# A change to a kernel

A Trainium2 kernel in Tile for eight cores. Each change is traced through the code before it is run; then its result is given, and at the end why.

## The inputs

From the reference program:

~~~python
kernel_name = 'mk_audio_tower_d1_tok_audfeat1024_r4_910d22'
~~~

The reference program's inputs, by name, type and shape, before any split over the cores:

~~~text
x: bfloat16 [32, 250, 256]
L0_tok_ln_gamma: bfloat16 [512]
L0_tok_ln_beta: bfloat16 [512]
L0_tok_W: bfloat16 [256, 512]
L0_tok_b: bfloat16 [256]
L0_attn_W_q: bfloat16 [256, 256]
L0_attn_W_k: bfloat16 [256, 256]
L0_attn_W_v: bfloat16 [256, 256]
L0_attn_b_q: bfloat16 [256]
L0_attn_b_k: bfloat16 [256]
L0_attn_b_v: bfloat16 [256]
L0_ffn_shared_up: bfloat16 [1024, 256]
L0_ffn_shared_gate: bfloat16 [1024, 256]
L0_ffn_shared_down: bfloat16 [256, 1024]
L0_ffn_routed_up: bfloat16 [7, 1024, 256]
L0_ffn_routed_gate: bfloat16 [7, 1024, 256]
L0_ffn_routed_down: bfloat16 [7, 256, 1024]
L0_ffn_router_w: bfloat16 [7, 256]
~~~

## The kernel

This version passes the check below.

~~~python
from concourse import bass, mybir
from concourse.dve_ops import TENSOR_TENSOR_REDUCE
from concourse.masks import make_identity
F32 = mybir.dt.float32
BF = mybir.dt.bfloat16
F16 = mybir.dt.float16
I32 = mybir.dt.int32
ACT = mybir.ActivationFunctionType
ALU = mybir.AluOpType
AX = mybir.AxisListType
CORES = ("core_a", "core_b", "hbm")
NB, T, D, FI, E, DFF = 4, 125, 256, 512, 7, 1024
TOK = NB * T
SL = 2 * TOK
GROUP = [list(range(8))]
GROUPS = [[7], [0, 1], [2, 3, 4], [5, 6]]
def input_shard_spec():
    return {
        "x": (CORES, None, None),
        "L0_ffn_shared_gate": (CORES, None),
        "L0_ffn_shared_up": (CORES, None),
        "L0_ffn_shared_down": (None, CORES),
        "L0_ffn_routed_gate": (None, CORES, None),
        "L0_ffn_routed_up": (None, CORES, None),
        "L0_ffn_routed_down": (None, None, CORES),
    }
def two(ap):
    return ap.rearrange("p (j t) -> p j t", j=2)
def kernel(tc, ins, outs):
    nc = tc.nc
    with (
        tc.sbuf_pool(name="const", bufs=1) as cp,
        tc.sbuf_pool(name="work", bufs=2) as wp,
        tc.psum_pool(name="psum", bufs=1) as pp,
    ):
        k = Kernel(tc, nc, ins, outs[0], cp, wp, pp)
        with tc.manual_schedule(engines={nc.tensor.engine, nc.scalar.engine, nc.vector.engine}):
            with tc.sbuf_pool(name="early", bufs=1) as ep:
                k.front(ep)
                k.gather()
            with tc.sbuf_pool(name="late", bufs=1, reuse_waits="tile") as lp:
                k.ffn(lp)
class Kernel:
    def __init__(self, tc, nc, ins, out, cp, wp, pp):
        self.tc, self.nc, self.ins, self.out = tc, nc, ins, out
        self.cp, self.wp, self.pp = cp, wp, pp
    def bank(self, shape, dt, tag="g"):
        return self.pp.tile(shape, dt, name=tag, tag=tag, bufs=4 if tag == "g" else 2)
    def front(self, ep):
        nc, ins, cp, wp, tc = self.nc, self.ins, self.cp, self.wp, self.tc
        zero = ep.tile([128, 512], BF, name="zero")
        nc.vector.memset(zero[:], 0.0)
        xt = ep.tile([T, NB, FI], BF, name="xt")
        wtok = ep.tile([128, 2, FI], BF, name="wtok")
        for b in range(NB):
            nc.sync.dma_start(out=xt[:, b, :], in_=ins["x"][b].rearrange("(t r) c -> t (r c)", r=2))
        gb = cp.tile([8, 128], BF, name="gb")
        rows = cp.tile([16, 128], BF, name="rows")
        nc.scalar.dma_start(out=wtok[:], in_=ins["L0_tok_W"].rearrange("(k p) f -> p k f", p=128))
        nc.scalar.dma_start(out=gb[0:4, :], in_=ins["L0_tok_ln_gamma"].rearrange("(c p) -> c p", p=128))
        nc.scalar.dma_start(out=gb[4:8, :], in_=ins["L0_tok_ln_beta"].rearrange("(c p) -> c p", p=128))
        nc.scalar.preload_act_table_set("natural_log_exp_and_others")
        ident = self.ident = cp.tile([128, 128], BF, name="ident")
        make_identity(nc, ident[:])
        eps = cp.tile([128, 1], F32, name="eps")
        nc.gpsimd.memset(eps[:], 1e-5)
        ones = cp.tile([1, 128], BF, name="ones")
        nc.gpsimd.memset(ones[:], 1.0)
        btok = cp.tile([1, D], BF, name="btok")
        nc.gpsimd.dma_start(out=btok[:], in_=ins["L0_tok_b"].rearrange("(o d) -> o d", o=1))
        nc.gpsimd.dma_start(out=rows[0:2, :], in_=ins["L0_attn_b_q"].rearrange("(c p) -> c p", p=128))
        nc.gpsimd.dma_start(out=rows[2:16, :], in_=ins["L0_ffn_router_w"].rearrange("e (c p) -> (e c) p", p=128))
        bv = cp.tile([T, D], BF, name="bv")
        nc.gpsimd.dma_start(out=bv[:], in_=ins["L0_attn_b_v"].rearrange("(o d) -> o d", o=1).broadcast_to([T, D]))
        wq = ep.tile([128, 2, D], BF, name="wq")
        wk = ep.tile([128, 2, D], BF, name="wk")
        wv = ep.tile([128, 2, D], BF, name="wv")
        gn = ep.tile([128, 8, D], BF, name="gn")
        un = ep.tile([128, 8, D], BF, name="un")
        dn = ep.tile([128, 2, 8, 128], BF, name="dn")
        nc.sync.dma_start(out=gn[:, 7, :], in_=ins["L0_ffn_shared_gate"][:, :])
        nc.sync.dma_start(out=un[:, 7, :], in_=ins["L0_ffn_shared_up"][:, :])
        nc.sync.dma_start(out=dn[:, :, 7, :], in_=ins["L0_ffn_shared_down"].rearrange("(k p) f -> p k f", p=128))
        nc.sync.dma_start(out=wq[:], in_=ins["L0_attn_W_q"].rearrange("(k p) f -> p k f", p=128))
        nc.sync.dma_start(out=wk[:], in_=ins["L0_attn_W_k"].rearrange("(k p) f -> p k f", p=128))
        nc.sync.dma_start(out=wv[:], in_=ins["L0_attn_W_v"].rearrange("(k p) f -> p k f", p=128))
        for a, b in ((0, 2), (2, 7)):
            nc.sync.dma_start(out=gn[:, a:b, :], in_=ins["L0_ffn_routed_gate"][a:b].rearrange("e p h -> p e h"))
            nc.sync.dma_start(out=un[:, a:b, :], in_=ins["L0_ffn_routed_up"][a:b].rearrange("e p h -> p e h"))
            for k in range(2):
                nc.sync.dma_start(out=dn[:, k, a:b, :], in_=ins["L0_ffn_routed_down"][a:b, k * 128:(k + 1) * 128, :].rearrange("e p f -> p e f"))
        mine = self.mine = [ep.tile([128, len(g), 768], BF, name=f"mine{i}") for i, g in enumerate(GROUPS)]
        full = self.full = [cp.tile([128, 8, len(g), 768], BF, name=f"full{i}") for i, g in enumerate(GROUPS)]
        self.w = {e: full[i][:, :, j, :] for i, g in enumerate(GROUPS) for j, e in enumerate(g)}
        junk = self.pp.tile([128, 512], F32, name="junk", tag="acc1")
        def warm(n):
            for _ in range(n):
                nc.tensor.matmul(junk[:], zero[:, 0:128], zero[:], start=True, stop=True)
        halves = []
        def wtrans(e):
            i, j = next((i, g.index(e)) for i, g in enumerate(GROUPS) if e in g)
            p = self.pp.tile([128, 768], BF, name="wt", tag="acc0")
            for k in range(2):
                nc.tensor.transpose(p[:, k * 128:(k + 1) * 128], gn[:, e, k * 128:(k + 1) * 128], ident[:])
            for k in range(2):
                nc.tensor.transpose(p[:, 256 + k * 128:256 + (k + 1) * 128], un[:, e, k * 128:(k + 1) * 128], ident[:])
            for k in range(2):
                nc.tensor.transpose(p[:, 512 + k * 128:512 + (k + 1) * 128], dn[:, k, e, :], ident[:])
            for h in range(2):
                halves.append(lambda h=h: nc.scalar.copy(mine[i][:, j, h * 384:(h + 1) * 384], p[:, h * 384:(h + 1) * 384]))
        def evac(n=1):
            for _ in range(n):
                halves.pop(0)()
        def stats(src, mv, j, name):
            st = wp.tile([T, 6], F32, name=name + "st")
            nc.vector.bn_stats(st[:], src)
            return lambda: nc.vector.bn_aggr(mv[:, j, :], st[:])
        def rsqrt(mv, name):
            r = wp.tile([T, 2], F32, name=name + "rs")
            nc.scalar.activation(r[:], mv[:, :, 1], ACT.Ln, bias=eps[0:T, :])
            nc.scalar.activation(r[:], r[:], ACT.Exp, scale=-0.5)
            return r
        def normalise(dst, src, mv, r, j):
            nc.vector.tensor_scalar(dst, src, mv[:, j, 0:1], r[:, j:j + 1], ALU.subtract, ALU.mult)
        h1 = self.h2 = cp.tile([T, NB, D], F32, name="h1")
        hnT = ep.tile([128, 2, TOK], BF, name="hnT")
        xn = [ep.tile([T, 2, FI], BF, name=f"xn{g}") for g in range(2)]
        hn = [x[:, :, 0:D] for x in xn]
        xnT = [ep.tile([128, 4, 2, T], BF, name=f"xnT{g}") for g in range(2)]
        mv1 = [wp.tile([T, 2, 2], F32, name=f"mv1{g}") for g in range(2)]
        mv2 = [wp.tile([T, 2, 2], F32, name=f"mv2{g}") for g in range(2)]
        mv3 = [wp.tile([T, 2, 2], F32, name=f"mv3{g}") for g in range(2)]
        wtT = ep.tile([128, 4, D], BF, name="wtT")
        wtg = ep.tile([128, 4, D], BF, name="wtg")
        colf = cp.tile([128, 4], F32, name="colf")
        colb = cp.tile([128, 4], BF, name="colb")
        brow = cp.tile([1, D], BF, name="brow")
        S = [slice(2 * g * T, (2 * g + 2) * T) for g in range(2)]
        B2 = [slice(2 * g, 2 * g + 2) for g in range(2)]
        def x_transpose(g):
            p = self.bank([128, 4, 2, T + 1], BF)
            for j in range(2):
                for c in range(4):
                    nc.tensor.transpose(p[:, c, j, 0:T], xn[g][:, j, c * 128:(c + 1) * 128], ident[0:T, 0:T])
                (nc.scalar.copy if j else nc.vector.tensor_copy)(xnT[g][:, :, j, :], p[:, :, j, 0:T])
        def project(g):
            q = self.bank([T, 2, D], F32)
            for j in range(2):
                for c in range(4):
                    nc.tensor.matmul(q[:, j, :], xnT[g][:, c, j, :], wtg[:, c, :], start=(c == 0), stop=False)
                nc.tensor.matmul(q[:, j, :], ones[:, 0:T], brow[:], start=False, stop=True)
                nc.scalar.activation(h1[:, 2 * g + j, :], q[:, j, :], ACT.Relu)
        def hn_transpose(g):
            p = self.bank([128, 2, 2, T + 1], BF)
            for c in range(2):
                for j in range(2):
                    nc.tensor.transpose(p[:, c, j, 0:T], hn[g][:, j, c * 128:(c + 1) * 128], ident[0:T, 0:T])
            nc.vector.tensor_copy(two(hnT[:, 0, S[g]]), p[:, 0, :, 0:T])
            nc.scalar.copy(two(hnT[:, 1, S[g]]), p[:, 1, :, 0:T])
        qT = ep.tile([128, 2, TOK], BF, name="qT")
        kT = ep.tile([128, 2, TOK], BF, name="kT")
        bqs = cp.tile([128, 2], BF, name="bqs")
        rwt = cp.tile([128, 14], BF, name="rwt")
        self.rw = rwt[:].rearrange("p (e c) -> p c e", c=2)
        vt = ep.tile([T, NB, D], BF, name="vt")
        pe = ep.tile([T, NB, T], BF, name="pe")
        peT = ep.tile([T, NB, T], BF, name="peT")
        nmax = cp.tile([T, NB], F32, name="nmax")
        rinv = cp.tile([T, NB], F32, name="rinv")
        onec = cp.tile([128, 1], BF, name="onec")
        nc.gpsimd.memset(onec[:], 1.0)
        hn3 = self.hn3 = cp.tile([T, NB, D], F16, name="hn3")
        hn3T = self.hn3T = cp.tile([128, 2, TOK], BF, name="hn3T")
        ident16 = self.ident16 = cp.tile([128, 128], F16, name="ident16")
        nc.gpsimd.tensor_copy(ident16[:], ident[:])
        def qk(g):
            pk = self.bank([128, 2, 2 * T], F32)
            pq = self.bank([128, 2, 2 * T], F32)
            for p, w in ((pk, wk), (pq, wq)):
                for m in range(2):
                    for k in range(2):
                        nc.tensor.matmul(p[:, m, :], w[:, k, m * 128:(m + 1) * 128], hnT[:, k, S[g]], start=(k == 0), stop=(k == 1))
            nc.scalar.copy(kT[:, :, S[g]], pk[:])
            nc.vector.tensor_scalar(qT[:, :, S[g]], pq[:], 0.0625, None, ALU.mult)
        def values(g):
            p = self.bank([T, 2, D], F32, "m")
            for j in range(2):
                b = 2 * g + j
                for k in range(2):
                    nc.tensor.matmul(p[:, j, :], hnT[:, k, b * T:(b + 1) * T], wv[:, k, :], start=(k == 0), stop=(k == 1))
            return lambda: nc.scalar.copy(vt[:, B2[g], :], p[:])
        def scores(g):
            sp = self.bank([T, 2, T], F32)
            for j in range(2):
                b = 2 * g + j
                kb = slice(b * T, (b + 1) * T)
                for k in range(2):
                    nc.tensor.matmul(sp[:, j, :], bqs[:, k:k + 1].broadcast_to([128, T]), kT[:, k, kb], start=(k == 0), stop=False)
                for k in range(2):
                    nc.tensor.matmul(sp[:, j, :], qT[:, k, kb], kT[:, k, kb], start=False, stop=(k == 1))
            nc.vector.tensor_reduce(nmax[:, B2[g]], sp[:], axis=AX.X, op=ALU.max, negate=True)
            for j in range(2):
                b = 2 * g + j
                nc.scalar.activation(pe[:, b, :], sp[:, j, :], ACT.Exp, bias=nmax[:, b:b + 1])
        def probs(g):
            p = self.bank([T, 2, T + 1], BF)
            for j in range(2):
                nc.tensor.transpose(p[:, j, 0:T], pe[:, 2 * g + j, :], ident[0:T, 0:T])
            nc.vector.tensor_copy(peT[:, B2[g], :], p[:, :, 0:T])
        def attend(g):
            z = self.bank([T, 2], F32, "m")
            p = self.bank([T, 2, D], F32)
            for j in range(2):
                nc.tensor.matmul(z[:, j:j + 1], peT[:, 2 * g + j, :], onec[0:T, :], start=True, stop=True)
            nc.vector.reciprocal(rinv[:, B2[g]], z[:])
            for j in range(2):
                b = 2 * g + j
                nc.tensor.matmul(p[:, j, :], peT[:, b, :], vt[:, b, :], start=True, stop=True)
            fs = []
            for j in range(2):
                b = 2 * g + j
                nc.vector.scalar_tensor_tensor(h1[:, b, :], p[:, j, :], rinv[:, b:b + 1], h1[:, b, :], ALU.mult, ALU.add)
            for j in range(2):
                fs.append(stats(h1[:, 2 * g + j, :], mv3[g], j, "c"))
            for f in fs:
                f()
            return rsqrt(mv3[g], "c")
        def ln3(g, r):
            for j in range(2):
                b = 2 * g + j
                normalise(hn3[:, b, :], h1[:, b, :], mv3[g], r, j)
        def hn3_transpose(g):
            p = self.bank([128, 2, 2, T + 1], F16)
            for j in range(2):
                for c in range(2):
                    nc.tensor.transpose(p[:, c, j, 0:T], hn3[:, 2 * g + j, c * 128:(c + 1) * 128], ident16[0:T, 0:T])
            nc.vector.tensor_copy(two(hn3T[:, 0, S[g]]), p[:, 0, :, 0:T])
            nc.scalar.copy(two(hn3T[:, 1, S[g]]), p[:, 1, :, 0:T])
        warm(5)
        wp2 = []
        for h in range(2):
            p = self.bank([128, 2, D], BF)
            for c in range(2):
                for k in range(2):
                    nc.tensor.transpose(p[:, c, k * 128:(k + 1) * 128], wtok[:, k, (2 * h + c) * 128:(2 * h + c + 1) * 128], ident[:])
            wp2.append(p)
        rp = self.bank([128, 8], BF, "m")
        nc.tensor.transpose(rp[:], gb[:], ident[0:8, 0:8])
        a0 = stats(xt[:, 0, :], mv1[0], 0, "a")
        a1 = stats(xt[:, 1, :], mv1[0], 1, "a")
        a0()
        a1()
        nc.scalar.copy(wtT[:, 0:2, :], wp2[0][:])
        r = rsqrt(mv1[0], "a")
        a0 = stats(xt[:, 2, :], mv1[1], 0, "a")
        nc.vector.tensor_copy(colf[:], rp[:, 0:4])
        nc.vector.tensor_copy(colb[:], rp[:, 4:8])
        a0()
        for j in range(2):
            normalise(xn[0][:, j, :], xt[:, j, :], mv1[0], r, j)
        stats(xt[:, 3, :], mv1[1], 1, "a")()
        nc.scalar.copy(wtT[:, 2:4, :], wp2[1][:])
        for c in range(2):
            nc.scalar.activation(wtg[:, c, :], wtT[:, c, :], ACT.Copy, scale=colf[:, c:c + 1])
        for c in range(2, 4):
            nc.gpsimd.tensor_scalar(wtg[:, c, :], wtT[:, c, :], colf[:, c:c + 1], None, ALU.mult)
        warm(2)
        x_transpose(0)
        bp = self.bank([1, D], F32, "m")
        nc.tensor.matmul(bp[:], ones[:, 0:1], btok[:], start=True, stop=False)
        for c in range(4):
            nc.tensor.matmul(bp[:], colb[:, c:c + 1], wtT[:, c, :], start=False, stop=(c == 3))
        r = rsqrt(mv1[1], "a")
        nc.scalar.copy(brow[:], bp[:])
        for j in range(2):
            normalise(xn[1][:, j, :], xt[:, 2 + j, :], mv1[1], r, j)
        wtrans(7)
        project(0)
        x_transpose(1)
        evac(2)
        rp = self.bank([128, 16], BF, "m")
        nc.tensor.transpose(rp[:], rows[:], ident[0:16, 0:16])
        a0 = stats(h1[:, 0, :], mv2[0], 0, "b")
        a1 = stats(h1[:, 1, :], mv2[0], 1, "b")
        a0()
        a1()
        nc.vector.tensor_scalar(bqs[:], rp[:, 0:2], 0.0625, None, ALU.mult)
        nc.vector.tensor_copy(rwt[:], rp[:, 2:16])
        project(1)
        r = rsqrt(mv2[0], "b")
        for j in range(2):
            normalise(hn[0][:, j, :], h1[:, j, :], mv2[0], r, j)
        a0 = stats(h1[:, 2, :], mv2[1], 0, "b")
        a1 = stats(h1[:, 3, :], mv2[1], 1, "b")
        wtrans(0)
        hn_transpose(0)
        a0()
        a1()
        r = rsqrt(mv2[1], "b")
        evac(2)
        for j in range(2):
            normalise(hn[1][:, j, :], h1[:, 2 + j, :], mv2[1], r, j)
        qk(0)
        v0 = values(0)
        for b in range(NB):
            nc.gpsimd.tensor_add(h1[:, b, :], h1[:, b, :], bv[:])
        hn_transpose(1)
        v0()
        scores(0)
        wtrans(1)
        qk(1)
        probs(0)
        v1 = values(1)
        evac(2)
        scores(1)
        v1()
        r = attend(0)
        wtrans(2)
        probs(1)
        ln3(0, r)
        evac(2)
        r = attend(1)
        hn3_transpose(0)
        wtrans(3)
        nc.scalar.preload_act_table_set("silu_and_others")
        ln3(1, r)
        hn3_transpose(1)
        evac(2)
        self.wtrans, self.evac = wtrans, evac
    def gather(self):
        tc, mine, full = self.tc, self.mine, self.full
        self.router()
        for e in range(4, E):
            self.wtrans(e)
            self.evac(2)
        with tc.collective(replica_groups=GROUP, shared_outs=[f[:] for f in full], sems=len(GROUPS)) as cc:
            for i in range(len(GROUPS)):
                cc.remote_dma_broadcast_einops(full[i][:], mine[i][:], remote_sem=cc.sems[i], repeat="R p e f -> S p R e f")
            for i in range(len(GROUPS)):
                cc.wait_inc(cc.sems[i], 16, acquire=[full[i][:]])
    def router(self):
        nc, cp = self.nc, self.cp
        lp = self.bank([T, NB, E], F32, "m")
        for b in range(NB):
            for k in range(2):
                nc.tensor.matmul(lp[:, b, :], self.hn3T[:, k, b * T:(b + 1) * T], self.rw[:, k, :], start=(k == 0), stop=(k == 1))
        iot = cp.tile([T, 2, NB, E], F32, name="iot")
        nc.gpsimd.iota(iot[:], pattern=[[0, 2], [0, NB], [1, E]], base=0, channel_multiplier=0, allow_small_or_imprecise_dtypes=True)
        lg = cp.tile([T, NB, 8], F32, name="lg")
        nc.gpsimd.memset(lg[:, :, E:], -3.0e38)
        nc.vector.tensor_copy(lg[:, :, 0:E], lp[:])
        mx = cp.tile([T, NB, 8], F32, name="mx")
        ix = cp.tile([T, NB, 8], mybir.dt.uint32, name="ix")
        for b in range(NB):
            nc.vector.max(mx[:, b, :], lg[:, b, :])
        for b in range(NB):
            nc.vector.max_index(ix[:, b, :], mx[:, b, :], lg[:, b, :])
        top = ix[:, :, 0:2].rearrange("p b i -> p i b").unsqueeze(3).broadcast_to([T, 2, NB, E])
        oh = self.oh = cp.tile([T, 2, NB, E], F32, name="oh")
        lt = cp.tile([T, 2, NB, E], F32, name="lt")
        mk = self.mk = cp.tile([T, NB, E], BF, name="mk")
        cm = self.cm = cp.tile([T, NB, E], BF, name="cm")
        nc.vector.tensor_tensor(oh[:], iot[:], top, ALU.is_equal)
        nc.vector.tensor_tensor(lt[:], iot[:], top, ALU.is_gt)
        nc.vector.tensor_tensor(mk[:], oh[:, 0], oh[:, 1], ALU.add)
        nc.vector.tensor_tensor(cm[:], lt[:, 0], lt[:, 1], ALU.add)
        ld = self.ld = cp.tile([T, NB, E], F32, name="ld")
        nc.vector.tensor_tensor(ld[:], lg[:, :, 0:E], mx[:, :, 0:1].broadcast_to([T, NB, E]), ALU.subtract)
        self.th = cp.tile([T, NB, E], F32, name="th")
    def slots_pe(self):
        nc = self.nc
        mk, cm = self.mk, self.cm
        sl = self.sl = self.bank([T, NB, E], F32, "m")
        nc.tensor.matmul(sl[:], self.upper[0:T, 0:T], mk[:], start=True, stop=False)
        for b in range(3):
            nc.tensor.matmul(sl[:, b + 1:, :], self.allone[0:T, 0:T], mk[:, b:b + 1, :].broadcast_to([T, 3 - b, E]), start=False, stop=False, skip_group_check=True)
        for b in range(NB):
            nc.tensor.matmul(sl[:], self.allone[0:T, 0:T], cm[:, b:b + 1, :].broadcast_to([T, NB, E]), start=False, stop=(b == 3))
        cn = self.cn = self.bank([T, 2, E], F32, "m")
        for i, src in enumerate((mk, cm)):
            for b in range(NB):
                nc.tensor.matmul(cn[:, i, :], self.allone[0:T, 0:T], src[:, b, :], start=(b == 0), stop=(b == 3))
    def ffn(self, lp):
        tc, nc, cp, wp, pp = self.tc, self.nc, self.cp, self.wp, self.pp
        allone = self.allone = cp.tile([128, 128], BF, name="allone")
        nc.gpsimd.memset(allone[:], 1.0)
        upper = self.upper = cp.tile([128, 128], BF, name="upper")
        nc.gpsimd.affine_select(upper[:], allone[:], pattern=[[1, 128]], compare_op=ALU.is_gt, fill=0.0, base=0, channel_multiplier=-1)
        slots16 = cp.tile([T, SL], F16, name="slots16")
        nc.gpsimd.iota(slots16[:], pattern=[[1, SL]], base=0, channel_multiplier=0, allow_small_or_imprecise_dtypes=True)
        slotid = cp.tile([T, 8], F32, name="slotid")
        nc.gpsimd.iota(slotid[:], pattern=[[T, 8]], base=0, channel_multiplier=1, allow_small_or_imprecise_dtypes=True)
        xg = cp.tile([128, 2, SL + TOK], BF, name="xg")
        nc.gpsimd.memset(xg[:, :, SL:], 0.0)
        yt = [cp.tile([128, 2, TOK], BF, name=f"yt{i}") for i in range(2)]
        for t in yt:
            nc.gpsimd.memset(t[:], 0.0)
        acc = [pp.tile([T, 2, D], F32, name=f"acc{g}", tag=f"acc{g}") for g in range(2)]
        P = cp.tile([T, NB, SL], F16, name="P")
        sb = cp.tile([T, 2, TOK], F16, name="sb")
        s12 = cp.tile([T, 2, NB], F32, name="s12")
        s16 = cp.tile([T, 2, NB], F16, name="s16")
        cnt = cp.tile([1, 2, 8], I32, name="cnt")
        rng = cp.tile([T, 2, E], F32, name="rng")
        hbufs = [cp.tile([128, 8, TOK], BF, name="hs0"), lp.tile([128, 8, TOK], BF, name="hs1")]
        def slots_dve():
            nc.vector.memset(cnt[:], 1)
            tmp = cp.tile([T, 2, NB, E], F32, name="tmp")
            nc.vector.tensor_tensor(tmp[:], self.oh[:], self.sl[:].unsqueeze(1).broadcast_to([T, 2, NB, E]), ALU.mult)
            nc.vector.reduce_sum(s12[:], tmp[:], axis=AX.X)
            nc.vector.tensor_copy(s16[:], s12[:])
            nc.vector.tensor_scalar(cnt[:, 0, 0:E], self.cn[0:1, 0, :], 1.0, None, ALU.max)
            nc.vector.tensor_copy(cnt[:, 1, 0:E], self.cn[0:1, 1, :])
            nc.vector.tensor_copy(rng[:, 0, :], self.cn[:, 1, :])
            nc.vector.tensor_tensor(rng[:, 1, :], self.cn[:, 0, :], rng[:, 0, :], ALU.add)
        pq = [wp.tile([T, TOK], F16, name=f"pq{i}", bufs=1) for i in range(2)]
        def build_p(h, b):
            c = slice(h * TOK, (h + 1) * TOK)
            q = pq[b % 2]
            nc.vector.tensor_scalar(q[:], slots16[:, c], s12[:, 0, b:b + 1], None, ALU.is_equal)
            nc.vector.tensor_scalar(P[:, b, c], slots16[:, c], s12[:, 1, b:b + 1], None, ALU.is_equal)
            if b % 2:
                for x in (b - 1, b):
                    nc.vector.tensor_tensor(P[:, x, c], P[:, x, c], pq[x % 2][:], ALU.add)
        def bcast_slots():
            for i in range(2):
                p = self.bank([T, NB, T], F32, "m")
                for b in range(NB):
                    nc.tensor.matmul(p[:, b, :], s16[:, i, b:b + 1].broadcast_to([T, T]), self.ident16[0:T, 0:T], start=True, stop=True)
                nc.scalar.copy(sb[:, i, :], p[:].rearrange("p b t -> p (b t)"))
        def dispatch(h):
            for d in range(2):
                p = self.bank([128, TOK], F32, "m")
                for b in range(NB):
                    nc.tensor.matmul(p[:], self.hn3[:, b, d * 128:(d + 1) * 128], P[:, b, h * TOK:(h + 1) * TOK], start=(b == 0), stop=(b == 3))
                nc.scalar.copy(xg[:, d, h * TOK:(h + 1) * TOK], p[:])
        w = self.w[7]
        hs = hbufs[0]
        def sgate(r):
            g = self.bank([128, TOK], F32)
            u = self.bank([128, TOK], F32)
            for k in range(2):
                nc.tensor.matmul(g[:], w[:, r, k * 128:(k + 1) * 128], self.hn3T[:, k, :], start=(k == 0), stop=(k == 1))
            for k in range(2):
                nc.tensor.matmul(u[:], w[:, r, 256 + k * 128:256 + (k + 1) * 128], self.hn3T[:, k, :], start=(k == 0), stop=(k == 1))
            s = wp.tile([128, TOK], BF, name="s")
            v = wp.tile([128, TOK], BF, name="v")
            nc.scalar.activation(s[:], g[:], ACT.Silu)
            nc.scalar.copy(v[:], u[:])
            nc.vector.tensor_tensor(hs[:, r, :], s[:], v[:], ALU.mult)
        def sdown(r):
            for b in range(NB):
                nc.tensor.matmul(acc[b // 2][:, b % 2, :], hs[:, r, b * T:(b + 1) * T], w[:, r, 512:768],
                                 start=(r == 0 and b % 2 == 0), stop=False, skip_group_check=True)
        why = "counts and offsets of a 500-token top-2 dispatch, clamped to at least 1 when written"
        def load_regs(eng, row, lo, hi):
            return nc.values_load_multi_w_load_instructions(
                cnt[0:1, row, :], engines=[eng.engine], min_val=lo, max_val=hi, skip_runtime_bounds_check_because=why)[1]
        def widths(eng):
            ns = load_regs(eng, 0, 1, TOK)
            for i in range(0, 8, 4):
                eng.move_shape([eng.shape_register(e) for e in range(i, i + 4)], [[(1, ns[e]), (1, 1), (1, 1), (1, 1)] for e in range(i, i + 4)])
        pieces = [(h, b) for h in range(2) for b in range(NB)]
        for r in range(10):
            if r < 8:
                sgate(r)
            if r == 0:
                nc.scalar.activation(self.th[:], self.ld[:], ACT.Tanh, scale=0.5)
            if r == 1:
                self.slots_pe()
                slots_dve()
            if r >= 1 and pieces:
                build_p(*pieces.pop(0))
            if r == 3:
                bcast_slots()
            if r == 4:
                widths(nc.tensor)
            if r == 5:
                widths(nc.scalar)
            if r == 6:
                dispatch(0)
            if r >= 2:
                sdown(r - 2)
        widths(nc.vector)
        offv = load_regs(nc.vector, 1, 0, SL)
        def dyn(eng, e, ap):
            return ap.shape_from_register(eng.shape_register(e))
        def slot_weights():
            ex = cp.tile([T, NB, E], F32, name="ex")
            den = cp.tile([T, NB, E], F32, name="den")
            nc.vector.tensor_scalar(den[:], self.th[:], -1.0, 1.0, ALU.mult, ALU.add)
            nc.vector.reciprocal(den[:], den[:])
            nc.vector.scalar_tensor_tensor(ex[:], self.th[:], 1.0, den[:], ALU.add, ALU.mult)
            zs = cp.tile([T, NB], F32, name="zs")
            ts = cp.tile([T, NB], F32, name="ts")
            nc.vector.reduce_sum(zs[:], ex[:], axis=AX.X)
            nc.vector.tensor_tensor(ex[:], ex[:], self.mk[:], ALU.mult)
            nc.vector.reduce_sum(ts[:], ex[:], axis=AX.X)
            nc.vector.scalar_tensor_tensor(ts[:], zs[:], 1e-9, ts[:], ALU.mult, ALU.add)
            nc.vector.reciprocal(ts[:], ts[:])
            W = cp.tile([T, NB, E], F16, name="W")
            nc.vector.tensor_tensor(W[:], ex[:], ts[:].unsqueeze(2).broadcast_to([T, NB, E]), ALU.mult)
            em = cp.tile([T, 8, E], F32, name="em")
            em2 = cp.tile([T, 8, E], F32, name="em2")
            sid = slotid[:].unsqueeze(2).broadcast_to([T, 8, E])
            nc.vector.tensor_tensor(em[:], sid, rng[:, 0:1, :].broadcast_to([T, 8, E]), ALU.is_ge)
            nc.vector.tensor_tensor(em2[:], sid, rng[:, 1:2, :].broadcast_to([T, 8, E]), ALU.is_lt)
            nc.vector.tensor_tensor(em[:], em[:], em2[:], ALU.mult)
            p = self.bank([T, 8, E], F32)
            for s in range(8):
                for b in range(NB):
                    nc.tensor.matmul(p[:, s, :], P[:, b, s * T:(s + 1) * T], W[:, b, :], start=(b == 0), stop=(b == 3))
            ws = cp.tile([T, 8], F32, name="ws")
            nc.vector.tensor_tensor(em[:], p[:], em[:], ALU.mult)
            nc.vector.reduce_sum(ws[:], em[:], axis=AX.X)
            return ws
        ya = lp.tile([128, 2, SL + TOK], BF, name="ya")
        ys = lp.tile([T, 8, D], BF, name="ys")
        cs = lp.tile([T, 8, TOK], BF, name="cs")
        cs_ops = []
        for s in range(8):
            q = lp.tile([T, TOK], BF, name="cq", bufs=2)
            cs_ops.append(lambda s=s, q=q: nc.vector.tensor_scalar(q[:], sb[:, 0, :], slotid[:, s:s + 1], None, ALU.is_equal))
            cs_ops.append(lambda s=s: nc.vector.tensor_scalar(cs[:, s, :], sb[:, 1, :], slotid[:, s:s + 1], None, ALU.is_equal))
            cs_ops.append(lambda s=s, q=q: nc.vector.tensor_tensor(cs[:, s, :], cs[:, s, :], q[:], ALU.add))
        xes, hss, ms = {}, {}, {}
        def fetch(e):
            xes[e] = wp.tile([128, 2, TOK], BF, name="xe")
            nc.vector.tensor_copy(xes[e][:], xg[:, :, 0:TOK] if e == 0 else xg[:, :, bass.ds(offv[e], TOK)])
        def rgate(e, r):
            pe = lambda ap: dyn(nc.tensor, e, ap)
            w, x = self.w[e], xes[e]
            if r == 0:
                hss[e] = hbufs[(e + 1) % 2]
            g = self.bank([128, TOK], F32)
            u = self.bank([128, TOK], F32)
            for k in range(2):
                nc.tensor.matmul(pe(g[:]), w[:, r, k * 128:(k + 1) * 128], pe(x[:, k, :]), start=(k == 0), stop=(k == 1))
            for k in range(2):
                nc.tensor.matmul(pe(u[:]), w[:, r, 256 + k * 128:256 + (k + 1) * 128], pe(x[:, k, :]), start=(k == 0), stop=(k == 1))
            s = wp.tile([128, TOK], BF, name="s")
            nc.scalar.activation(dyn(nc.scalar, e, s[:]), dyn(nc.scalar, e, g[:]), ACT.Silu)
            dv = lambda ap: dyn(nc.vector, e, ap)
            nc.vector.custom_op(TENSOR_TENSOR_REDUCE, out=dv(hss[e][:, r, :]), in0=dv(u[:]), in1=dv(s[:]), s0=0.0, s1=1.0)
        def rdown(e, r):
            pe = lambda ap: dyn(nc.tensor, e, ap)
            w = self.w[e]
            if r == 0:
                ms[e] = [self.bank([128, TOK], F32, "m") for c in range(2)]
            for c in range(2):
                nc.tensor.matmul(pe(ms[e][c][:]), w[:, r, 512 + c * 128:512 + (c + 1) * 128], pe(hss[e][:, r, :]), start=(r == 0), stop=(r == 7))
            if r == 7:
                y = yt[e % 2]
                for c in range(2):
                    nc.scalar.activation(dyn(nc.scalar, e, y[:, c, :]), dyn(nc.scalar, e, ms[e][c][:]), ACT.Copy)
                nc.vector.tensor_copy(ya[:, :, bass.ds(offv[e], TOK)], y[:])
        fetch(0)
        dispatch(1)
        pending = []
        for e in range(E):
            for r in range(8):
                rgate(e, r)
                if (e, r) == (0, 2):
                    fetch(1)
                if r == 2 and 1 <= e < E - 1:
                    fetch(e + 1)
                if (e, r) == (2, 0):
                    ws = slot_weights()
                if cs_ops and r % 2 and e >= 1:
                    cs_ops.pop(0)()
                pending.append((e, r))
                while len(pending) > (3 if pending[0][1] == 0 else 2):
                    rdown(*pending.pop(0))
        for x in pending:
            rdown(*x)
        for op in cs_ops:
            op()
        for s in range(8):
            p = self.bank([T, D], BF)
            for c in range(2):
                nc.tensor.transpose(p[:, c * 128:(c + 1) * 128], ya[:, c, s * T:(s + 1) * T], self.ident[:])
            if s % 2:
                nc.vector.tensor_scalar(ys[:, s, :], p[:], ws[:, s:s + 1], None, ALU.mult)
            else:
                nc.scalar.activation(ys[:, s, :], p[:], ACT.Copy, scale=ws[:, s:s + 1])
        fin = [lp.tile([T, 2, D], BF, name=f"fin{g}") for g in range(2)]
        allf = [lp.tile([T, 8, 2, D], BF, name=f"allf{g}") for g in range(2)]
        for g in range(2):
            for s in range(8):
                for j in range(2):
                    b = 2 * g + j
                    nc.tensor.matmul(acc[g][:, j, :], cs[:, s, b * T:(b + 1) * T], ys[:, s, :], start=False, stop=(s == 7), skip_group_check=True)
            nc.vector.tensor_tensor(fin[g][:], acc[g][:], self.h2[:, 2 * g:2 * g + 2, :], ALU.add)
        with tc.collective(replica_groups=GROUP, shared_outs=[a[:] for a in allf], sems=2) as cc:
            for g in range(2):
                cc.remote_dma_broadcast_einops(allf[g][:], fin[g][:], remote_sem=cc.sems[g], repeat="R p b f -> S p R b f")
            for g in range(2):
                cc.wait_inc(cc.sems[g], 16, acquire=[allf[g][:]])
        o = self.out.rearrange("(r g b) t d -> g t r b d", r=8, g=2)
        for g in range(2):
            for r in range(8):
                (nc.sync if r % 2 else nc.scalar).dma_start(out=o[g][:, r], in_=allf[g][:, r])
~~~

## The check

Each version is built for the chip and then run in the instruction-level simulator with its race detector on. The run must end, and the outputs must be finite and agree with the reference within bounds. A version can fail by a data race, a semaphore race, a deadlock, NaN or inf, wrong values, a read of memory that it has not written, or a refusal by the build. The simulator fills memory that was never written with NaN and refuses most reads of bytes that still belong to an earlier tile. Tile gives a tile its slot at its first write; tiles of one tag take their slots in the order in which the code first writes them, while other ready work may be reordered; a deadlock over slots is found when the kernel is built.

## Change 1, to the kernel above

~~~diff
--- before.py
+++ after.py
@@ -34,10 +34,9 @@
         tc.psum_pool(name="psum", bufs=1) as pp,
     ):
         k = Kernel(tc, nc, ins, outs[0], cp, wp, pp)
-        with tc.manual_schedule(engines={nc.tensor.engine, nc.scalar.engine, nc.vector.engine}):
+        with tc.manual_schedule(engines={nc.tensor.engine, nc.scalar.engine, nc.vector.engine, nc.gpsimd.engine}):
             with tc.sbuf_pool(name="early", bufs=1) as ep:
                 k.front(ep)
-                k.gather()
             with tc.sbuf_pool(name="late", bufs=1, reuse_waits="tile") as lp:
                 k.ffn(lp)
 class Kernel:
@@ -56,9 +55,9 @@
             nc.sync.dma_start(out=xt[:, b, :], in_=ins["x"][b].rearrange("(t r) c -> t (r c)", r=2))
         gb = cp.tile([8, 128], BF, name="gb")
         rows = cp.tile([16, 128], BF, name="rows")
-        nc.scalar.dma_start(out=wtok[:], in_=ins["L0_tok_W"].rearrange("(k p) f -> p k f", p=128))
         nc.scalar.dma_start(out=gb[0:4, :], in_=ins["L0_tok_ln_gamma"].rearrange("(c p) -> c p", p=128))
         nc.scalar.dma_start(out=gb[4:8, :], in_=ins["L0_tok_ln_beta"].rearrange("(c p) -> c p", p=128))
+        nc.scalar.dma_start(out=wtok[:], in_=ins["L0_tok_W"].rearrange("(k p) f -> p k f", p=128))
         nc.scalar.preload_act_table_set("natural_log_exp_and_others")
         ident = self.ident = cp.tile([128, 128], BF, name="ident")
         make_identity(nc, ident[:])
@@ -92,14 +91,17 @@
         mine = self.mine = [ep.tile([128, len(g), 768], BF, name=f"mine{i}") for i, g in enumerate(GROUPS)]
         full = self.full = [cp.tile([128, 8, len(g), 768], BF, name=f"full{i}") for i, g in enumerate(GROUPS)]
         self.w = {e: full[i][:, :, j, :] for i, g in enumerate(GROUPS) for j, e in enumerate(g)}
-        junk = self.pp.tile([128, 512], F32, name="junk", tag="acc1")
+        self.nw = 0
         def warm(n):
+            junk = self.pp.tile([128, 512], F32, name="junk", tag=f"acc{self.nw % 2}")
+            self.nw += 1
             for _ in range(n):
                 nc.tensor.matmul(junk[:], zero[:, 0:128], zero[:], start=True, stop=True)
         halves = []
         def wtrans(e):
             i, j = next((i, g.index(e)) for i, g in enumerate(GROUPS) if e in g)
-            p = self.pp.tile([128, 768], BF, name="wt", tag="acc0")
+            p = self.pp.tile([128, 768], BF, name="wt", tag=f"acc{self.nw % 2}")
+            self.nw += 1
             for k in range(2):
                 nc.tensor.transpose(p[:, k * 128:(k + 1) * 128], gn[:, e, k * 128:(k + 1) * 128], ident[:])
             for k in range(2):
@@ -236,36 +238,36 @@
                     nc.tensor.transpose(p[:, c, j, 0:T], hn3[:, 2 * g + j, c * 128:(c + 1) * 128], ident16[0:T, 0:T])
             nc.vector.tensor_copy(two(hn3T[:, 0, S[g]]), p[:, 0, :, 0:T])
             nc.scalar.copy(two(hn3T[:, 1, S[g]]), p[:, 1, :, 0:T])
-        warm(5)
-        wp2 = []
+        gather = tc.collective(replica_groups=GROUP, shared_outs=[f[:] for f in full], sems=len(GROUPS))
+        cc = gather.__enter__()
+        def send(i):
+            cc.remote_dma_broadcast_einops(full[i][:], mine[i][:], remote_sem=cc.sems[i], repeat="R p e f -> S p R e f")
+        warm(6)
+        rp = self.bank([128, 8], BF, "m")
+        nc.tensor.transpose(rp[:], gb[:], ident[0:8, 0:8])
+        warm(2)
+        a0 = stats(xt[:, 0, :], mv1[0], 0, "a")
+        a1 = stats(xt[:, 1, :], mv1[0], 1, "a")
+        a0()
+        nc.vector.tensor_copy(colf[:], rp[:, 0:4])
+        a1()
+        r = rsqrt(mv1[0], "a")
+        a0 = stats(xt[:, 2, :], mv1[1], 0, "a")
+        nc.vector.tensor_copy(colb[:], rp[:, 4:8])
+        a0()
+        for j in range(2):
+            normalise(xn[0][:, j, :], xt[:, j, :], mv1[0], r, j)
         for h in range(2):
             p = self.bank([128, 2, D], BF)
             for c in range(2):
                 for k in range(2):
                     nc.tensor.transpose(p[:, c, k * 128:(k + 1) * 128], wtok[:, k, (2 * h + c) * 128:(2 * h + c + 1) * 128], ident[:])
-            wp2.append(p)
-        rp = self.bank([128, 8], BF, "m")
-        nc.tensor.transpose(rp[:], gb[:], ident[0:8, 0:8])
-        a0 = stats(xt[:, 0, :], mv1[0], 0, "a")
-        a1 = stats(xt[:, 1, :], mv1[0], 1, "a")
-        a0()
+            nc.scalar.copy(wtT[:, 2 * h:2 * h + 2, :], p[:])
+        a1 = stats(xt[:, 3, :], mv1[1], 1, "a")
         a1()
-        nc.scalar.copy(wtT[:, 0:2, :], wp2[0][:])
-        r = rsqrt(mv1[0], "a")
-        a0 = stats(xt[:, 2, :], mv1[1], 0, "a")
-        nc.vector.tensor_copy(colf[:], rp[:, 0:4])
-        nc.vector.tensor_copy(colb[:], rp[:, 4:8])
-        a0()
-        for j in range(2):
-            normalise(xn[0][:, j, :], xt[:, j, :], mv1[0], r, j)
-        stats(xt[:, 3, :], mv1[1], 1, "a")()
-        nc.scalar.copy(wtT[:, 2:4, :], wp2[1][:])
-        for c in range(2):
-            nc.scalar.activation(wtg[:, c, :], wtT[:, c, :], ACT.Copy, scale=colf[:, c:c + 1])
-        for c in range(2, 4):
-            nc.gpsimd.tensor_scalar(wtg[:, c, :], wtT[:, c, :], colf[:, c:c + 1], None, ALU.mult)
-        warm(2)
         x_transpose(0)
+        for c in range(4):
+            (nc.vector if c % 2 else nc.gpsimd).tensor_scalar(wtg[:, c, :], wtT[:, c, :], colf[:, c:c + 1], None, ALU.mult)
         bp = self.bank([1, D], F32, "m")
         nc.tensor.matmul(bp[:], ones[:, 0:1], btok[:], start=True, stop=False)
         for c in range(4):
@@ -276,28 +278,32 @@
             normalise(xn[1][:, j, :], xt[:, 2 + j, :], mv1[1], r, j)
         wtrans(7)
         project(0)
+        evac(1)
         x_transpose(1)
-        evac(2)
+        evac(1)
+        send(0)
         rp = self.bank([128, 16], BF, "m")
         nc.tensor.transpose(rp[:], rows[:], ident[0:16, 0:16])
         a0 = stats(h1[:, 0, :], mv2[0], 0, "b")
         a1 = stats(h1[:, 1, :], mv2[0], 1, "b")
         a0()
         a1()
-        nc.vector.tensor_scalar(bqs[:], rp[:, 0:2], 0.0625, None, ALU.mult)
-        nc.vector.tensor_copy(rwt[:], rp[:, 2:16])
+        wtrans(0)
         project(1)
         r = rsqrt(mv2[0], "b")
         for j in range(2):
             normalise(hn[0][:, j, :], h1[:, j, :], mv2[0], r, j)
         a0 = stats(h1[:, 2, :], mv2[1], 0, "b")
         a1 = stats(h1[:, 3, :], mv2[1], 1, "b")
-        wtrans(0)
+        warm(2)
         hn_transpose(0)
+        evac(1)
         a0()
         a1()
         r = rsqrt(mv2[1], "b")
-        evac(2)
+        nc.vector.tensor_scalar(bqs[:], rp[:, 0:2], 0.0625, None, ALU.mult)
+        nc.vector.tensor_copy(rwt[:], rp[:, 2:16])
+        evac(1)
         for j in range(2):
             normalise(hn[1][:, j, :], h1[:, 2 + j, :], mv2[1], r, j)
         qk(0)
@@ -305,39 +311,41 @@
         for b in range(NB):
             nc.gpsimd.tensor_add(h1[:, b, :], h1[:, b, :], bv[:])
         hn_transpose(1)
+        wtrans(1)
         v0()
         scores(0)
-        wtrans(1)
+        evac(2)
+        send(1)
         qk(1)
         probs(0)
         v1 = values(1)
-        evac(2)
+        wtrans(2)
         scores(1)
         v1()
         r = attend(0)
-        wtrans(2)
+        evac(1)
+        wtrans(3)
         probs(1)
+        evac(1)
         ln3(0, r)
+        wtrans(4)
         evac(2)
         r = attend(1)
+        wtrans(5)
         hn3_transpose(0)
-        wtrans(3)
+        wtrans(6)
+        evac(2)
         nc.scalar.preload_act_table_set("silu_and_others")
+        warm(2)
         ln3(1, r)
         hn3_transpose(1)
-        evac(2)
-        self.wtrans, self.evac = wtrans, evac
-    def gather(self):
-        tc, mine, full = self.tc, self.mine, self.full
         self.router()
-        for e in range(4, E):
-            self.wtrans(e)
-            self.evac(2)
-        with tc.collective(replica_groups=GROUP, shared_outs=[f[:] for f in full], sems=len(GROUPS)) as cc:
-            for i in range(len(GROUPS)):
-                cc.remote_dma_broadcast_einops(full[i][:], mine[i][:], remote_sem=cc.sems[i], repeat="R p e f -> S p R e f")
-            for i in range(len(GROUPS)):
-                cc.wait_inc(cc.sems[i], 16, acquire=[full[i][:]])
+        evac(4)
+        send(2)
+        send(3)
+        for i in range(len(GROUPS)):
+            cc.wait_inc(cc.sems[i], 16, acquire=[full[i][:]])
+        gather.__exit__(None, None, None)
     def router(self):
         nc, cp = self.nc, self.cp
         lp = self.bank([T, NB, E], F32, "m")
~~~

### Trace

1. The hunks in order.
 - `manual_schedule` gains `nc.gpsimd.engine`; the call `k.gather()` goes, and its work moves into `front`.
 - The `wtok` load moves behind the two `gb` loads on the scalar queue.
 - `junk` and the `wt` tiles alternate between tags `acc0` and `acc1` by `self.nw % 2`. Both tags have one slot, from the pool's `bufs=1`.
 - The collective over `full` is entered by hand before `warm(6)`; `send(i)` is new.
 - The opening is reordered: `rp`, `colf`, `colb`, the two `wtok` transposes, the stats; `wtg` goes to GpSimd and Vector.
 - `evac`, `wtrans`, `warm` and `send` calls are interleaved anew; the reads of the second `rp` (`bqs`, `rwt`) move later.
 - `wtrans(4..6)` move before the router; then come `evac(4)`, `send(2)`, `send(3)`, four waits and `__exit__`.

2. PSUM total. `g` has 4 slots, `m` has 2, `acc0` and `acc1` one each: 8 banks. `junk` is 512 x 4 = 2048 B; `wt` is 768 x 2 = 1536 B. Each fits one bank.

3. Slots of the acc tags. nw=0 `warm(6)` acc0; 1 `warm(2)` acc1; 2 `wtrans(7)` acc0; 3 `wtrans(0)` acc1; 4 `warm(2)` acc0; 5 `wtrans(1)` acc1; 6 `wtrans(2)` acc0; 7 `wtrans(3)` acc1; 8 `wtrans(4)` acc0; 9 `wtrans(5)` acc1; 10 `wtrans(6)` acc0; 11 `warm(2)` acc1. The last one, before `ln3(1, r)`, follows `wtrans(5)` in acc1. Have the halves of 5 been read by then?

4. The `halves` queue by hand. After `wtrans(7)`: evac 1 and 1 take 7a, 7b. `wtrans(0)`: evac 1 and 1 take 0a, 0b. `wtrans(1)`: `evac(2)` takes 1a, 1b. `wtrans(2)`: `evac(1)` takes 2a, `wtrans(3)`, `evac(1)` takes 2b. `wtrans(4)`, then `evac(2)` takes 3a, 3b. `wtrans(5)`, `wtrans(6)`, then `evac(2)` takes 4a, 4b. The queue now holds 5a, 5b, 6a, 6b. `warm(2)` then asks for acc1, which tile 5 holds, and 5a, 5b are read only by `evac(4)`, after `self.router()`.

5. Does that close into a cycle? TensorE is under `manual_schedule`, so its stream is: `wtrans(5)`, `hn3_transpose(0)`, `wtrans(6)`, `warm(2)`, `hn3_transpose(1)`, the router's matmuls. `warm(2)`'s first matmul needs the slot of tile 5, free only after scalar copies 5a and 5b. The scalar stream is: 4a, 4b, the table preload, then the `nc.scalar.copy(two(hn3T[:, 1, S[g]]), p[:, 1, :, 0:T])` of `hn3_transpose(1)`, then 5a, 5b, 6a, 6b.

6. That scalar copy for g=1 reads `p`, which is written by the TensorE transposes of `hn3_transpose(1)`. Those stand behind `warm(2)` on TensorE. So: `warm(2)` waits for 5a and 5b; 5a waits, in scalar order, for the g=1 copy; the copy waits for the g=1 transposes; the transposes stand behind `warm(2)`. This is a cycle of four edges. Could the scheduler move 5a ahead of the copy? `manual_schedule` names `nc.scalar.engine` and `nc.tensor.engine`, so both keep the written order. Could `junk` take another slot? The tag is `f"acc{self.nw % 2}"` with nw=11, so acc1, and `pp` has `bufs=1`.

7. The count is checked again, since everything hangs on parity. `self.nw = 0`. Calls that raise it, in textual order: `warm(6)`, `warm(2)`, `wtrans(7)`, `wtrans(0)`, `warm(2)` before `hn_transpose(0)`, `wtrans(1)`, `wtrans(2)`, `wtrans(3)`, `wtrans(4)`, `wtrans(5)`, `wtrans(6)`, `warm(2)`: twelve, so the last uses index 11. The old `warm(2)` before `x_transpose(0)` is among the removed lines, and the one after the first `rp` is index 1. `x_transpose`, `project` and `qk` do not touch `nw`. The parity stands. Even with acc0 instead, tile 6 would hold that slot with 6a and 6b just as late, so the cycle does not depend on the parity.

8. The same question at `wtrans(6)`, index 10: it needs acc0 of tile 4, whose reads 4a, 4b are written after it. On scalar they stand behind the `rsqrt` of `attend(1)` and the g=0 copy of `hn3_transpose(0)`, and the g=0 transposes precede `wtrans(6)` on TensorE. No edge comes back, so only a delay results.

9. Earlier reuses: index 4 follows 7a, 7b; index 5 follows 0a, 0b; index 7 follows 1a, 1b; index 8 follows 2a, 2b; index 9 follows 3a, 3b. All reads are written first.

10. Tag `m`: `rp` (gb), `bp`, `rp` (rows), values(0), values(1), z(0), z(1), router. values(1) takes the slot of the rows `rp`, and `bqs` and `rwt` are read before `qk(0)`. z(0) takes the slot of values(0) after `v0()`. These hold.

11. `wtg`: all four columns are written, c=0, 2 on GpSimd and c=1, 3 on Vector, from SBUF `wtT` and `colf`, before `project(0)`. GpSimd touches no PSUM here. `colf` is written before its first read.

12. Sends: `send(0)` follows 7a, 7b; `send(1)` follows 1b; `send(2)` follows 4b; `send(3)` follows 6b. Each of the 16 halves is popped once. What `__enter__` puts on GpSimd is not printed, and the Trainium skill does not say; the finding does not rest on it.

13. Weighing. The cycle of steps 5 and 6 holds on every schedule that keeps the written order of TensorE and ScalarE, and it concerns a slot, so it should be met when the kernel is built. No race or unwritten read comes before it. The forecast is a deadlock over tag `acc1` at the last `warm(2)`.

Verdict before the run: it deadlocks (chance of passing: 4 in 100).

### Result

The version deadlocked.

~~~text
concourse.bass_interp.DeadlockException: Deadlock detected!
Tile junk_538 (needed by I-539, InstMatmult from kernel.py::99) is waiting for a slot of tag 'acc1' of pool 'psum' (bufs=1); all of that tag's slots are held by wt_514.
If the tiles on a line above must be live at the same time, raise bufs= for their tag or give some of them another tag.
Core 0, ins I-540, InstMatmult from kernel.py::99 deadlocked waiting for instruction I-539, InstMatmult from kernel.py::99 to start in instruction I-540
Core 0, ins I-544, InstMatmult from kernel.py::238 deadlocked waiting for instruction I-540, InstMatmult from kernel.py::99 to start in instruction I-544
Core 0, ins I-545, InstMatmult from kernel.py::238 deadlocked waiting for instruction I-544, InstMatmult from kernel.py::238 to start in instruction I-545
Core 0, ins I-546, InstMatmult from kernel.py::238 deadlocked waiting for instruction I-544, InstMatmult from kernel.py::238 to start in instruction I-546
Core 0, ins I-548, InstTensorCopy from kernel.py::239 deadlocked waiting for instruction I-545, InstMatmult from kernel.py::238 to complete in instruction I-548
Core 0, ins I-548, InstTensorCopy from kernel.py::239 deadlocked waiting for instruction I-547, InstMatmult from kernels/tile
~~~

## Trying a fix

Steps 5 and 6 found this fault: junk_538, tag acc1, is the last warm(2), I-539 and I-540; wt_514 is wtrans(5); I-544 to I-546 are hn3_transpose(1). The repair must put 5a and 5b before that transpose's scalar copy. Other acc reuses close no cycle.

~~~diff
--- before.py
+++ after.py
@@ -335,5 +335,5 @@
         hn3_transpose(0)
         wtrans(6)
-        evac(2)
+        evac(4)
         nc.scalar.preload_act_table_set("silu_and_others")
         warm(2)
@@ -341,5 +341,5 @@
         hn3_transpose(1)
         self.router()
-        evac(4)
+        evac(2)
         send(2)
         send(3)
~~~

ScalarE now copies 4a, 4b, 5a and 5b before the last warm(2), and their transposes all stand earlier on TensorE, so acc1 comes free. Sixteen halves are still popped, with 6a and 6b before send(3). No space total changes. The remaining risk is a fault that the deadlock hid, above all in the collective held open across front with GpSimd in written order; the sends and waits give no visible cycle. Chance of passing: 82 in 100.

The patched version passed the check.

The pass confirms that releasing `acc1` before the last `warm(2)` cures the fault, and that the collective held open across `front` hid no other fault from this check; the patched version was not run on a chip. Both copies are moved, none added: 5a and 5b now stand before the g=1 copy of `hn3_transpose(1)`. The fix text says that the repair must use this order, but it is not the only one: in change 1, moving the last `warm(2)` behind `evac(4)` should also serve, untested.

## Why change 1 failed

A one-slot tag comes free only after the last access of its tile, here a reader, and under `manual_schedule` that reader, if its engine is listed, cannot pass work written before it in the region on its own engine; code and message fit the rule. Before the change, `junk` was one tile, allocated once in `acc1` and reused by both `warm` calls, and all `wt` tiles went to `acc0`, each copied out in the written order before the next `wtrans`.

On a chip. The build stops while the instructions are being ordered, so no program exists and nothing reaches a chip.

The trace in hindsight. Steps 3 to 6 decided it, and their slots and order of halves recount correctly. Step 7's count of twelve holds, as does its side claim: on `acc0` the halves of expert 6 would be as late. Step 12 left open what `__enter__` puts on GpSimd; the patched version keeps that line and passes, which settles it for the check only. The wait at `wtrans(6)` in step 8 also stays and closes no ring, as the trace found.

To carry over. When a new tile takes a one-slot tag under a fixed engine order, find which tile holds that slot and check that none of its readers is queued behind work that depends on something ordered after the new tile's first write.
